# A change to a kernel

A Trainium2 kernel in raw Bass. Each change is traced through the code before it is run; then its result is given, and at the end why.

## The inputs

From the reference program:

~~~python
kernel_name = 'mk_decoder_postln_d2_seqx_r4_0d7c41'
~~~

The reference program's inputs, by name, type and shape:

~~~text
x: float32 [4, 512, 256]
ctx_1024: float32 [4, 1601, 256]
mask_BxS2_bk0: bool [4, 1601]
L0_attn_Wqkv: float32 [256, 768]
L0_attn_bqkv: float32 [768]
L0_attn_Wout: float32 [256, 256]
L0_attn_bout: float32 [256]
L0_attn_omega: float32 [2, 16, 16, 32]
L0_attn_quad_nodes: float32 [2]
L0_attn_quad_weights: float32 [2]
L0_xattn_W: float32 [256, 512]
L0_xattn_b: float32 [256]
L0_ffn_Wr: float32 [256, 8]
L0_ffn_br: float32 [8]
L0_ffn_ln_g: float32 [256]
L0_ffn_ln_b: float32 [256]
L0_ffn_W1: float32 [8, 256, 1024]
L0_ffn_b1: float32 [8, 1024]
L0_ffn_W2: float32 [8, 1024, 256]
L0_ffn_b2: float32 [8, 256]
L1_attn_in_proj_weight: float32 [3072, 256]
L1_attn_in_proj_bias: float32 [3072]
L1_attn_out_proj_weight: float32 [256, 1024]
L1_attn_out_proj_bias: float32 [256]
L1_xattn_kv_gate: float32 []
L1_xattn_gamma_media: float32 [256]
L1_xattn_beta_media: float32 [256]
L1_xattn_gamma_lat: float32 [256]
L1_xattn_beta_lat: float32 [256]
L1_xattn_Wq: float32 [256, 512]
L1_xattn_Wk: float32 [256, 512]
L1_xattn_Wv: float32 [256, 512]
L1_xattn_Wout: float32 [512, 256]
L1_ffn_gate_w: float32 [256, 8]
L1_ffn_w1: float32 [8, 256, 1024]
L1_ffn_b1: float32 [8, 1024]
L1_ffn_w2: float32 [8, 1024, 256]
L1_ffn_b2: float32 [8, 256]
~~~

## The kernel

This version passes the check below. Parts that the changes do not touch are left out, as marked.

~~~python
from contextlib import ExitStack
import numpy as np
import concourse.bass as bass
from concourse import mybir
F32 = mybir.dt.float32
F32R = mybir.dt.float32r
I32 = mybir.dt.int32
U32 = mybir.dt.uint32
U8 = mybir.dt.uint8
ALU = mybir.AluOpType
ACT = mybir.ActivationFunctionType
AX_X = mybir.AxisListType.X
P = 128
B, S, D = 4, 512, 256
KD = D // P
J = S // P
T = B * J
LN_EPS = 1e-5
E, F = 8, 1024
# ... lines 20 to 25 left out
def layer0_attention(nc, sc, g):
    ctx = ExitStack()
    numbers = g["a_sems"] = []
    with ctx:
        def sb(name, shape, dt=F32):
            return ctx.enter_context(nc.sbuf_tensor("a_" + name, shape, dt))
        def sem(name):
            s = ctx.enter_context(nc.semaphore("a_" + name))
            numbers.append(s.num)
            return s
# ... lines 36 to 77 left out
        mv = sb("mv", [P, 4, 2])
        ve = sb("ve", [P, 4])
        rs = sb("rs", [P, 4])
# ... lines 81 to 110 left out
        def uses(g_, place):
            b, s = g_ // J + 1, g_ % J
            made = []
# ... lines 114 to 197 left out
        def _(pool):
            n = [0]
            def link(ins):
                n[0] += 1
                ins.then_inc(pchain, 1)
                pool.wait_ge(pchain, n[0])
# ... lines 204 to 208 left out
            nc.gpsimd.tensor_scalar(fscale[:, 3:4], nodes[:, 0:1], 0.0, 2.0, ALU.max, ALU.mult).then_inc(consts, 1)
            nc.gpsimd.tensor_scalar(fscale[:, 1:2], nodes[:, 0:1], -1.0, None, ALU.mult).then_inc(consts, 1)
            nc.gpsimd.tensor_scalar(fscale[:, 2:3], nodes[:, 1:2], 0.0, 1.0 / M0, ALU.max, ALU.mult).then_inc(consts, 1)
            pool.wait_ge(consts, 5)
            nc.gpsimd.tensor_tensor(fscale[:, 0:1], fscale[:, 3:4], g["half"][:], ALU.pow).then_inc(consts, 1)
            def square(t):
# ... lines 215 to 217 left out
                nc.gpsimd.tensor_tensor(sq[:, t % 2, :], qk[:, t % J, :], qk[:, t % J, :], ALU.mult).then_inc(squared, 1)
            def scale(t):
# ... lines 220 to 223 left out
            def residual_input(b):
# ... lines 225 to 227 left out
                nc.gpsimd.tensor_tensor(x, x, bout[:, None, :].to_broadcast([P, J, D]), ALU.add).then_inc(xres_ready, 1)
            def rstd(i, t, mv_ready, ready):
                at = 2 * i + t % 2
                pool.wait_ge(mv_ready, t + 1)
                link(nc.gpsimd.tensor_scalar(ve[:, at:at + 1], mv[:, at, 1:2], LN_EPS, None, ALU.add))
                nc.gpsimd.tensor_tensor(rs[:, at:at + 1], ve[:, at:at + 1], g["mhalf"][:], ALU.pow).then_inc(ready, 1)
# ... lines 234 to 258 left out
        def _(act):
# ... lines 260 to 292 left out
            def turned(dst):
                turns[0] += 1
                act.wait_ge(turn_done, turns[0])
                nc.scalar.copy(dst[:], PS[:, TURN, 0:D].rearrange("p (k n) -> p k n", k=KD)).then_inc(turn_moved, 1)
# ... lines 297 to 315 left out
        def _(dve):
            n = [0]
            wides, outs = [0], [0]
            def token(ins):
                n[0] += 1
                ins.then_inc(chain, 1)
                return n[0]
            def link(ins):
                dve.wait_ge(chain, token(ins))
            def mean(b, k):
# ... lines 326 to 329 left out
                nc.vector.reduce_sum(csum[:, k:k + 1], ctxT[:], AX_X).then_inc(mean_ready, 1)
# ... lines 331 to 359 left out
            def clip(use):
# ... lines 361 to 370 left out
                nc.vector.tensor_scalar(dst, dst, fscale[:, 2:3], None, ALU.mult).then_inc(q_ready, 1)
# ... lines 372 to 405 left out
            def statistics(i, t, r, ready):
                at = 2 * i + t % 2
                link(nc.vector.bn_stats(bn[:, at, :], r))
                nc.vector.bn_aggr(mv[:, at, :], bn[:, at, :]).then_inc(ready, 1)
            def first_residual(t):
# ... lines 411 to 416 left out
                nc.vector.tensor_tensor(r, PS[:, OUT, 0:D], X[:, t, :], ALU.add).then_inc(out_read, 1)
                dve.wait_ge(out_read, outs[0])
                statistics(0, t, r, mv1_ready)
            def second_residual(t):
# ... lines 421 to 426 left out
                nc.vector.tensor_tensor(r, PS[:, OUT, 0:D], x1pb[:, t % 2, :], ALU.add).then_inc(out_read, 1)
                dve.wait_ge(out_read, outs[0])
                statistics(1, t, r, mv2_ready)
            def first_norm(t):
# ... lines 431 to 435 left out
                nc.vector.tensor_scalar(x1[:, t % 2, :], r1[:, t % 2, :], mv[:, at, 0:1], rs[:, at:at + 1],
                                        ALU.subtract, ALU.mult).then_inc(x1_ready, 1)
            def second_norm(t):
                dve.wait_ge(rs2_ready, t + 1)
                at = 2 + t % 2
                nc.vector.tensor_scalar(X[:, t, :], r2[:, t % 2, :], mv[:, at, 0:1], rs[:, at:at + 1],
                                        ALU.subtract, ALU.mult).then_inc(x2_ready, 1)
            def logits(t):
                outs[0] += 1
                dve.wait_ge(out_done, outs[0])
                nc.vector.tensor_tensor(LG[:, t, :], PS[:, OUT, 0:E], brt[:], ALU.add).then_inc(out_read, 1)
            def context(b):
                outs[0] += 1
                dve.wait_ge(out_done, outs[0])
                nc.vector.tensor_tensor(pb[:, b % 2, :], PS[:, OUT, 0:D], bx[:], ALU.add).then_inc(out_read, 1)
# ... lines 451 to 497 left out
        def _(pe):
            turns, wides, outs = [0], [0], [0]
            def fill(use):
# ... lines 501 to 515 left out
                elif kind == "f":
# ... lines 517 to 520 left out
                    half, at = p // 4, slice(64 * (p % 4 // 2), 64 * (p % 4 // 2) + 64)
# ... lines 522 to 531 left out
            def scores(t, k):
                b, first, pair = t // J, t % J // 2 * 2, 4 * (t % 2)
# ... lines 534 to 551 left out
            def weigh(t):
                b, first, pair = t // J, t % J // 2 * 2, 4 * (t % 2)
                later = first > 0
                if t >= 1:
                    pe.wait_ge(av_moved, t)
                if later:
                    pe.wait_ge(wide_read, WIDE_USE["S", b] + 1)
                pe.wait_ge(zeroed, 3)
                pe.wait_ge(masked, 2 * ROUNDS * (t + 1))
                for h in range(2):
                    def out(i, c):
                        return PS[32 * i:32 * i + HW0, AV, 2 * P * h + c:2 * P * (h + 1)]
                    for i in range(4):
                        nc.tensor.matmul(out(i, 0), v1[:, b % 2, first, 2 * (pair + i) + h, :], even[:, h, i, :],
                                         start=True, stop=False)
                    if later:
                        for i in range(4):
                            nc.tensor.matmul(out(i, 0), state[:, pair + i, h, :],
                                             qfT[:, b % 2, pair + i, first * P:(first + 2) * P], start=False, stop=False)
                    for i in range(4):
                        mm = nc.tensor.matmul(out(i, P), v1[:, b % 2, first + 1, 2 * (pair + i) + h, :], odd[:, h, i, :],
                                              start=False, stop=True)
                mm.then_inc(av_done, 1)
# ... lines 575 to 667 left out
        def sb(name, shape, dt=F32):
            return ctx.enter_context(nc.sbuf_tensor("f%d_%s" % (layer, name), shape, dt))
        def sem(name):
            return ctx.enter_context(nc.semaphore("f%d_%s" % (layer, name)))
# ... lines 672 to 688 left out
def dispatch(nc, g, layer, slot, tile_expert, gates, load_expert, b1, b2, b_loaded):
# ... lines 690 to 695 left out
    with ctx:
        def sb(name, shape, dt=F32):
            return ctx.enter_context(nc.sbuf_tensor("d%d_%s" % (layer, name), shape, dt))
        def sem(name):
            return ctx.enter_context(nc.semaphore("d%d_%s" % (layer, name)))
        before = sb("before", [P, P])
# ... lines 702 to 720 left out
        at = sb("at", [P, TC, E])
# ... lines 722 to 727 left out
        stats_ready, rs_ready, xn_done, xn_ready = sem("stats_ready"), sem("rs_ready"), sem("xn_done"), sem("xn_ready")
        if layer == 0:
# ... lines 730 to 733 left out
            mv = sb("mv", [P, T, 2])
            rs = sb("rs", [P, T])
# ... lines 736 to 747 left out
        def _(pool):
# ... lines 749 to 759 left out
            if layer == 0:
                pool.wait_ge(stats_ready, T)
                nc.gpsimd.tensor_scalar(rs[:], mv[:, :, 1], LN_EPS, None, ALU.add).then_inc(rs_ready, 1)
                pool.wait_ge(rs_ready, 1)
                nc.gpsimd.tensor_tensor(rs[:], rs[:], g["mhalf"][:].to_broadcast([P, T]), ALU.pow).then_inc(rs_ready, 1)
# ... lines 765 to 775 left out
        def _(act):
            act.wait_ge(ex_in, 1)
            if C == 1:
                nc.scalar.activation(ex[:], ex[:], ACT.Exp).then_inc(ex_done, 1)
            else:
                nc.scalar.activation(gd[:], gd[:], ACT.Exp).then_inc(ex_done, 1)
        @block.vector
        def _(dve):
            n = [0]
            def link(ins):
                n[0] += 1
                ins.then_inc(chain, 1)
                dve.wait_ge(chain, n[0])
            dve.wait_ge(consts, 6)
            link(nc.vector.tensor_scalar(less[:], iotaf[:, 0:E], -100.0, None, ALU.add))
            for c in range(C):
                src = LG if c == 0 else lg2
                link(nc.vector.reduce_max(top[:, c, :], src[:], AX_X))
                link(nc.vector.tensor_tensor(eq[:], src[:], top[:, c, :, None].to_broadcast([P, T, E]), ALU.is_equal))
                link(nc.vector.tensor_scalar(cand[:], eq[:], -100.0, None, ALU.mult))
                link(nc.vector.tensor_tensor(cand[:], cand[:], iotaf[:, None, 0:E].to_broadcast([P, T, E]), ALU.add))
                link(nc.vector.tensor_reduce(low[:], cand[:], AX_X, ALU.min))
                ins = nc.vector.tensor_tensor(oh[:, :, c, :], less[:, None, :].to_broadcast([P, T, E]),
                                              low[:, :, None].to_broadcast([P, T, E]), ALU.is_equal)
                if c < C - 1:
                    link(ins)
                    link(nc.vector.tensor_scalar(lg2[:], oh[:, :, c, :], -1e30, None, ALU.mult))
                    link(nc.vector.tensor_tensor(lg2[:], lg2[:], LG[:], ALU.add))
                else:
                    ins.then_inc(oh_ready, 1)
            if C == 1:
                nc.vector.tensor_tensor(ex[:], LG[:], top[:, 0, :, None].to_broadcast([P, T, E]),
# ... lines 808 to 810 left out
            if layer == 0:
                for t in range(T):
                    nc.vector.bn_stats(bn[:, t, :], X[:, t, :]).then_inc(bchain, 1)
                for t in range(T):
                    dve.wait_ge(bchain, t + 1)
                    nc.vector.bn_aggr(mv[:, t, :], bn[:, t, :]).then_inc(stats_ready, 1)
            dve.wait_ge(ex_done, 1)
            if C == 1:
                link(nc.vector.reduce_sum(gd[:], ex[:], AX_X))
                link(nc.vector.reciprocal(gates[:, :, 0], gd[:]))
            else:
                link(nc.vector.tensor_scalar(low[:], gd[:], 1.0, None, ALU.add))
                link(nc.vector.reciprocal(gates[:, :, 0], low[:]))
                link(nc.vector.tensor_tensor(gates[:, :, 1], gates[:, :, 0], gd[:], ALU.mult))
# ... lines 825 to 828 left out
            link(nc.vector.tensor_tensor_scan(flat(cum), flat(again), flat(tot), 0.0, ALU.mult, ALU.add))
            link(nc.vector.tensor_scalar(slotf[:, 0:T], iotaf[:, 0:T], float(P), None, ALU.mult))
            link(nc.vector.tensor_tensor(more[:], cum[:, :, TC - 1:TC].to_broadcast([P, E, T]),
                                         slotf[:, None, 0:T].to_broadcast([P, E, T]), ALU.is_gt))
            link(nc.vector.reduce_sum(ntile[:], more[:], AX_X))
            link(nc.vector.tensor_tensor_scan(tend[:], ones[:, 0:E], ntile[:], 0.0, ALU.mult, ALU.add))
            link(nc.vector.tensor_tensor(row0[:], tend[:], ntile[:], ALU.subtract))
            link(nc.vector.tensor_scalar(row0[:], row0[:], float(P), None, ALU.mult))
            link(nc.vector.tensor_tensor(base[:], cum[:], tot[:], ALU.subtract))
            link(nc.vector.tensor_tensor(base[:], base[:], row0[:, :, None].to_broadcast([P, E, TC]), ALU.add))
            link(nc.vector.tensor_tensor(at[:], PS[:, 0, 0:TC * E].rearrange("p (n e) -> p n e", e=E),
                                         base[:].rearrange("p e n -> p n e"), ALU.add))
            link(nc.vector.tensor_tensor(at[:], at[:], oh[:].rearrange("p t c e -> p (t c) e"), ALU.mult))
            link(nc.vector.reduce_sum(slotf[:], at[:], AX_X))
            nc.vector.tensor_copy(slot[:], slotf[:]).then_inc(slot_ready, 1)
            if layer == 0:
                dve.wait_ge(rs_ready, 2)
                dve.wait_ge(ln_loaded, 32)
                for t in range(T):
                    link(nc.vector.tensor_scalar(xn[:, t, :], X[:, t, :], mv[:, t, 0:1], rs[:, t:t + 1],
                                                 ALU.subtract, ALU.mult))
                    link(nc.vector.tensor_tensor(xn[:, t, :], xn[:, t, :], lng[:], ALU.mult))
                    nc.vector.tensor_tensor(xn[:, t, :], xn[:, t, :], lnb[:], ALU.add).then_inc(xn_ready, 1)
            link(nc.vector.tensor_tensor(past[:], iotaf[:, :, None].to_broadcast([P, NT + 2, E]),
                                         tend[:, None, :].to_broadcast([P, NT + 2, E]), ALU.is_ge))
            link(nc.vector.reduce_sum(tef[:], past[:], AX_X))
# ... lines 855 to 863 left out
def multiply(nc, g, layer, w1, w2, b1, b2, tile_expert, load_expert, w_loaded, b_loaded):
# ... lines 865 to 871 left out
    with ctx:
        def sb(name, shape, dt=F32):
            return ctx.enter_context(nc.sbuf_tensor("m%d_%s" % (layer, name), shape, dt))
        def sem(name):
            return ctx.enter_context(nc.semaphore("m%d_%s" % (layer, name)))
        own = sb("own", [P, KD * F])
# ... lines 878 to 883 left out
        own_ready = sem("own_ready")
# ... lines 885 to 916 left out
        def _(pe):
# ... lines 918 to 924 left out
            def hidden(i):
                pe.wait_ge(own_ready, i + 1)
# ... lines 927 to 929 left out
                for c in range(KF):
                    for k in range(KD):
                        mm = nc.tensor.matmul(PS[:, HB + 2 * (i % 2) + c // 4, (c % 4) * P:(c % 4 + 1) * P],
                                              own[:, k * F + c * P:k * F + (c + 1) * P], xT[:, i % 2, k, :],
# ... lines 934 to 957 left out
        def activate(eng, i, e):
# ... lines 959 to 961 left out
            for c in range(KF):
                src = PS[:, HB + 2 * (i % 2) + c // 4, (c % 4) * P:(c % 4 + 1) * P]
                bias = b1[:, bass.ds(e * KF + c, 1)]
                if layer == 0:
                    ins = nc.vector.tensor_scalar(hT[:, i % 2, c, :], src, bias, 0.0, ALU.add, ALU.max)
# ... lines 967 to 970 left out
        def _(act):
            def turned(i):
                act.wait_ge(xT_done, i + 1)
                if i >= 2:
                    act.wait_ge(h_done, i - 1)
                nc.scalar.copy(xT[:, i % 2], PS[:, XB + i % 2, 0:D].rearrange("p (k n) -> p k n", k=KD)).then_inc(xT_ready, 1)
            act.wait_ge(b_loaded, 32)
            turned(0)
            turned(1)
            for i in range(NT):
                if i + 2 < NT:
                    turned(i + 2)
# ... lines 983 to 985 left out
        def _(dve):
            def fetch(i):
# ... lines 988 to 992 left out
                nc.vector.tensor_copy(own[:], w1[:, bass.ds(e * (KD * F), KD * F)]).then_inc(own_ready, 1)
            dve.wait_ge(b_loaded, 32)
            fetch(0)
            for i in range(NT + 1):
# ... lines 997 to 1000 left out
                if i >= 1:
# ... lines 1002 to 1005 left out
                    nc.vector.tensor_tensor(y[:, (i - 1) % 2, :], PS[:, YB + (i - 1) % 2, 0:D], b2[:, bass.ds(e * D, D)], ALU.add)\
                        .then_inc(y_ready, 1)
def collect(nc, g, layer, slot, gates, room):
# ... lines 1009 to 1013 left out
    with ctx:
        def sb(name, shape, dt=F32):
            return ctx.enter_context(nc.sbuf_tensor("c%d_%s" % (layer, name), shape, dt))
        def sem(name):
            return ctx.enter_context(nc.semaphore("c%d_%s" % (layer, name)))
        yg = room[:, 0:T * C * D].rearrange("p (t c d) -> p t c d", t=T, c=C)
        bn, mv, ve, rs = sb("bn", [P, T, 6]), sb("mv", [P, T, 2]), sb("ve", [P, T]), sb("rs", [P, T])
        gathered = [sem("gathered%d" % i) for i in range(T // GROUP)]
        chain, stats_ready, rs_ready = sem("chain"), sem("stats_ready"), sem("rs_ready")
# ... lines 1023 to 1026 left out
        def _(sp):
            if layer == 1:
                for q in range(T // GROUP):
                    sp.wait_ge(x_ready, q + 1)
                    at = slice(q * GROUP, (q + 1) * GROUP)
# ... lines 1032 to 1034 left out
        def _(pool):
            for q in range(T // GROUP + LAG):
# ... lines 1037 to 1041 left out
                if q >= LAG:
                    at = slice((q - LAG) * GROUP, (q - LAG + 1) * GROUP)
                    pool.wait_ge(stats_ready, q - LAG + 1)
                    nc.gpsimd.tensor_scalar(ve[:, at], mv[:, at, 1], LN_EPS, None, ALU.add).then_inc(ve_ready, 1)
                    pool.wait_ge(ve_ready, q - LAG + 1)
                    nc.gpsimd.tensor_tensor(rs[:, at], ve[:, at], g["mhalf"][:].to_broadcast([P, GROUP]), ALU.pow)\
                        .then_inc(rs_ready, 1)
        @block.vector
        def _(dve):
            n = [0]
            def link(ins):
                n[0] += 1
                ins.then_inc(chain, 1)
                dve.wait_ge(chain, n[0])
            for q in range(T // GROUP + LAG):
                if q < T // GROUP:
                    dve.wait_ge(gathered[q], 16 * GROUP * C)
                    tiles = range(q * GROUP, (q + 1) * GROUP)
                    for c in range(C):
                        for t in tiles:
                            ins = nc.vector.scalar_tensor_tensor(X[:, t, :], yg[:, t, c, :], gates[:, t, c:c + 1],
                                                                 X[:, t, :], ALU.mult, ALU.add)
# ... lines 1064 to 1067 left out
                    for t in tiles:
                        ins = nc.vector.bn_aggr(mv[:, t, :], bn[:, t, :])
                    ins.then_inc(stats_ready, 1)
                if q >= LAG:
                    dve.wait_ge(rs_ready, q - LAG + 1)
                    for t in range((q - LAG) * GROUP, (q - LAG + 1) * GROUP):
                        ins = nc.vector.tensor_scalar(X[:, t, :], X[:, t, :], mv[:, t, 0:1], rs[:, t:t + 1],
                                                      ALU.subtract, ALU.mult)
# ... lines 1076 to 1078 left out
H1, HD1 = 16, 64
P1 = H1 * HD1
NB1 = 3 * P1 + D
BF16 = mybir.dt.bfloat16
def layer1_weights(nc, ctx, g):
    w = g["l1_w"] = ctx.enter_context(nc.sbuf_tensor("l1_w", [P, KD, 3 * P1], F32))
# ... lines 1085 to 1089 left out
    def prepare(pool, chain):
        whole = w[0:1].rearrange("p k n -> p (k n)")[:, 0:NB1]
        first = w[0:1].rearrange("p k n -> p (k n)")[:, NB1:NB1 + NB1 // 2].bitcast(BF16)
        n = [0]
        def link(ins):
            n[0] += 1
            ins.then_inc(chain, 1)
            pool.wait_ge(chain, n[0])
        pool.dma_start(whole, g["L1_attn_b"][0:1, :]).then_inc(b_loaded, 16)
        pool.wait_ge(g["consts"], g["n_consts"])
        link(nc.gpsimd.tensor_copy(ones3[:], g["ones"][0:3, :]))
        pool.wait_ge(b_loaded, 16)
        for i in range(3):
            if i >= 1:
                pool.wait_ge(sent, 16 * i)
            link(nc.gpsimd.tensor_copy(first, whole))
            pool.dma_start(bias[i:i + 1, :], first).then_inc(sent, 16)
            if i < 2:
                link(nc.gpsimd.tensor_tensor(whole, whole, first, ALU.subtract))
        pool.wait_ge(sent, 48)
        for k in range(KD):
            for part in range(3):
                at = slice(part * P1, (part + 1) * P1)
                pool.dma_start(w[:, k, at], g["L1_attn_w"][:, k, at]).then_inc(loaded, 16)
        g["l1_loads"] = 3 * KD
    g["l1_prepare"] = prepare
def layer1_attention(nc, top, g):
    ctx = ExitStack()
    with ctx:
        def sb(name, shape, dt=F32):
            return ctx.enter_context(nc.sbuf_tensor("l1_" + name, shape, dt))
        def sem(name):
            return ctx.enter_context(nc.semaphore("l1_" + name))
        PS, X, ident = g["PS"], g["X"], g["ident"]
        w, w_loaded = g["l1_w"], g["l1_loaded"]
        wo = sb("wo", [P, KF, D])
        wo_loaded = sem("wo_loaded")
        RING, PB, OB = 4, 4, 6
        bias, ones3, bias_sent = g["l1_bias"], g["l1_ones3"], g["l1_bias_sent"]
# ... lines 1129 to 1137 stand in the diff
        r = sb("r", [P, B, D])
        bn, mv, ve, rs = sb("bn", [P, B, 6]), sb("mv", [P, B, 2]), sb("ve", [P, B]), sb("rs", [P, B])
# ... lines 1140 to 1146 stand in the diff
        TURNED = B // 2
        CHUNKS = [(s, n) for s in range(B) for n in range(4)] + [(s, n) for s in range(B) for n in (4, 5)]
        USES = TURNED + len(CHUNKS)
        QK = TURNED + 4 * B
        PAIRS = sorted(((s, t) for s in range(B) for t in range(B)), key=max)
        POOL_PAIRS = (2, 5, 8, 11, 14)
        NP = len(POOL_PAIRS)
        def tile(s, grp):
            return X[:, s * J + grp, :]
        def heads(grp, s, part):
# ... lines 1157 to 1169 stand in the diff
            g["clear"](sp, 1)
        @block.gpsimd
        def _(pool):
            for grp in range(J):
# ... lines 1174 to 1188 stand in the diff
            def move(grp, u):
                n = grp * USES + u
                act.wait_ge(ring_done, n + 1)
                if u < TURNED:
                    dst = xT[:, 2 * u:2 * u + 2].rearrange("p s k n -> p (s k n)")
                else:
                    s, m = CHUNKS[u - TURNED]
                    dst = qkv[:, grp % 2, s, m * 512:(m + 1) * 512]
                    if grp >= 2 and u == TURNED:
                        act.wait_ge(o_ready, (grp - 1) * B)
# ... lines 1199 to 1215 stand in the diff
                n = grp * B + s
                act.wait_ge(oT_done, n + 1)
                if n >= 2:
                    act.wait_ge(proj_done, n - 1)
                nc.scalar.copy(oT[:, s % 2].rearrange("p c n -> p (c n)"),
# ... lines 1221 to 1241 stand in the diff
            def token(ins):
                n[0] += 1
                ins.then_inc(chain, 1)
                return n[0]
# ... lines 1246 to 1261 stand in the diff
                s, t = PAIRS[i]
# ... lines 1263 to 1317 stand in the diff
            def fill(grp, u):
                n = grp * USES + u
                if n >= RING:
                    pe.wait_ge(ring_free, n - RING + 1)
                bank = PS[:, n % RING, :]
                if u < TURNED:
                    for i in range(2):
                        for k in range(KD):
                            mm = nc.tensor.transpose(bank[:, (i * KD + k) * P:(i * KD + k + 1) * P],
                                                     tile(2 * u + i, grp)[:, k * P:(k + 1) * P], ident[:])
                else:
                    s, m = CHUNKS[u - TURNED]
                    if u == TURNED:
                        pe.wait_ge(ring_free, grp * USES + TURNED)
                    at = slice(m * 512, (m + 1) * 512)
                    nc.tensor.matmul(bank, ones3[:], bias[:, at], start=True, stop=False)
                    for k in range(KD):
                        mm = nc.tensor.matmul(bank, xT[:, s, k, :], w[:, k, at], start=False, stop=(k == KD - 1))
                mm.then_inc(ring_done, 1)
            def turn_out(grp, s):
                n = grp * B + s
                pe.wait_ge(o_ready, n + 1)
                if n >= 1:
                    pe.wait_ge(oT_ready, n)
                for c in range(KF):
                    mm = nc.tensor.transpose(PS[:, OB + c // 4, (c % 4) * P:(c % 4 + 1) * P],
                                             o[:, s, c * P:(c + 1) * P], ident[:])
                mm.then_inc(oT_done, 1)
            def project(grp, s):
# ... lines 1347 to 1352 left out
                nc.tensor.matmul(out, ones3[:], bias[:, 3 * P1:NB1], start=True, stop=False)
                for c in range(KF):
                    mm = nc.tensor.matmul(out, oT[:, s % 2, c, :], wo[:, c, :], start=False, stop=(c == KF - 1))
                mm.then_inc(proj_done, 1)
            pe.wait_ge(w_loaded, 16 * g["l1_loads"])
            pe.wait_ge(bias_sent, 48)
            for u in range(USES):
                fill(0, u)
            for grp in range(J):
                if grp + 1 < J:
                    for u in range(USES):
# ... lines 1364 to 1372 left out
def layer1_cross(nc, top, g):
# ... lines 1374 to 1386 left out
    NPC = len(PIECES)
# ... lines 1388 to 1392 left out
    with ctx:
        def sb(name, shape, dt=F32):
            return ctx.enter_context(nc.sbuf_tensor("x_" + name, shape, dt))
        def sem(name):
            return ctx.enter_context(nc.semaphore("x_" + name))
# ... lines 1398 to 1406 left out
        NS = CT + J
        bn, mv, ve, rs = sb("bn", [P, NS, 6]), sb("mv", [P, NS, 2]), sb("ve", [P, NS]), sb("rs", [P, NS])
# ... lines 1409 to 1426 left out
        stats_ready, eps_added, rs_ready, ln_ready = sem("stats_ready"), sem("eps_added"), sem("rs_ready"), sem("ln_ready")
# ... lines 1428 to 1432 left out
        summed, av_done, o_ready = sem("summed"), sem("av_done"), sem("o_ready")
# ... lines 1434 to 1444 left out
        def uses(s, gi):
            made = []
            if s == -1:
                if gi == 0:
                    for i in range(len(CGROUPS)):
                        made += turns(0, i)
                    made += [("q", 0, 0)] + [("K", 0, 0, c) for c in range(NG)]
                return made
            b, i = s // UB, s % UB
            p = i // 2
            if exists(s):
                if i % 2 == 0:
                    made += [("K", b, p, NG - 1)] if gi == 0 and s > 0 else []
                    made.append(("V", b, p, gi))
                else:
                    nb, np_ = (b, p + 1) if p + 1 < PAIRS_X else (b + 1, 0)
                    if nb < B:
                        made.append(("K", nb, np_, gi - 1) if gi >= 1 else ("q", nb, np_))
                at = (i - TURN_SLOT) * NG + gi
                if b + 1 < B and 0 <= at < KD * len(CGROUPS):
                    made.append(("N", b + 1) + divmod(at, KD))
            if b >= 1:
                if i == 2 and gi in (2, 4):
                    made.append(("O", b - 1, gi // 2 - 1))
                if i in (4, 5) and gi in (1, 3):
                    made.append(("x" if gi == 1 else "L", b - 1, i - 4))
            return made
# ... lines 1472 to 1500 left out
        def key_cols(c):
            return slice(EDGES[c] * P, EDGES[c + 1] * P)
        def piece_of(t):
            return next(k for k, (lo, hi) in enumerate(PIECES) if lo <= t < hi)
        def scores_at(u, t):
            k = piece_of(t)
            first = 2 * ((u * NPC + k) % 2)
            at = t - PIECES[k][0]
            return first, slice(at * QN, (at + 1) * QN)
# ... lines 1510 to 1533 left out
        def _(pool):
            def rstd(b):
                pool.wait_ge(stats_ready, b + 1)
                nc.gpsimd.tensor_scalar(ve[:], mv[:, :, 1], LN_EPS, None, ALU.add).then_inc(eps_added, 1)
                pool.wait_ge(eps_added, b + 1)
                nc.gpsimd.tensor_tensor(rs[:], ve[:], g["mhalf"][:].to_broadcast([P, NS]), ALU.pow).then_inc(rs_ready, 1)
            def rstd_out(b):
                pool.wait_ge(mv2_ready, J * (b + 1))
                nc.gpsimd.tensor_scalar(ve2[:], mv2[:, :, 1], LN_EPS, None, ALU.add).then_inc(eps2_added, 1)
                pool.wait_ge(eps2_added, b + 1)
                nc.gpsimd.tensor_tensor(rs2[:], ve2[:], g["mhalf"][:].to_broadcast([P, J]), ALU.pow).then_inc(rs2_ready, 1)
            nc.gpsimd.memset(mv[:, CT - 1, :], 1.0).then_inc(consts, 1)
            nc.gpsimd.memset(kvT[:, :, :, KEYS:KT * P], 0.0).then_inc(consts, 1)
            def add_up(u, k):
# ... lines 1548 to 1551 left out
                if k < 7:
                    first = tile[:, 0:2, :] if k == 0 else total2[:]
                    ins = nc.gpsimd.tensor_tensor(total2[:], first, tile[:, 2 * k + 2:2 * k + 4, :], ALU.add)
                elif k == 7:
                    if u >= 1:
                        pool.wait_ge(av_done, u * NG)
                    ins = nc.gpsimd.tensor_tensor(total[:], total2[:, 0, :], total2[:, 1, :], ALU.add)
                else:
                    ins = nc.gpsimd.tensor_tensor(total[:], total[:], tile[:, KT - 1, :], ALU.add)
                ins.then_inc(summed, 1)
            rstd(0)
            for s in SLOTS:
                b, i = s // UB, s % UB
                for gi in range(NG):
                    if s >= 0 and i == 3 and gi == 0 and b + 1 < B:
                        rstd(b + 1)
                    if s >= 0 and i == 3 and gi == 0 and b >= 1:
                        rstd_out(b - 1)
                    for u, ks_ in ((s - 2, {0: (4, 5), 1: (6, 7, 8)}), (s - 1, {1: (0,), 2: (1, 2), 3: (3,)})):
                        if exists(u) and u < UNITS - 1:
                            for k in ks_.get(gi, ()):
                                add_up(u, k)
        @block.scalar
        def _(act):
            def move(use):
                act.wait_ge(ring_done, USE[use] + 1)
                src = bank(use)
                if use[0] == "N":
# ... lines 1580 to 1586 left out
                    ins = nc.scalar.activation(dst, src[:, 0:wd], ACT.Identity, bias=cols[:, at + KD + k:at + KD + k + 1],
                                               scale=cols[:, at + k:at + k + 1])
# ... lines 1589 to 1597 left out
                else:
                    _, b, half = use
                    if (b, half) > (0, 0):
                        act.wait_ge(ring_done, USE[("L", b - 1, 1) if half == 0 else ("L", b, 0)] + 1)
                    ins = nc.scalar.copy(x5T[:].rearrange("p j k n -> p (j k n)"), src)
                ins.then_inc(moved, 1)
            def exponent(u, c):
                act.wait_ge(lowered, u * NPC + LOWERED[c])
                p_ = pt[:, u % 2, EDGES[c]:EDGES[c + 1], :]
                nc.scalar.activation(p_, p_, ACT.Exp).then_inc(exp_done, 1)
            act.wait_ge(w_loaded, 16 * 6)
            act.wait_ge(mask_ready, 1)
            for s in SLOTS:
                for gi in range(NG):
# ... lines 1612 to 1618 left out
                    if exists(s):
                        b = s // UB
                        for t in TILES[gi]:
# ... lines 1622 to 1625 left out
                            first, half = scores_at(s, t)
                            nc.scalar.activation(pt[:, s % 2, t, :].rearrange("p (h n) -> p h n", h=2),
                                                 PS[:, first:first + 2, half], ACT.Identity,
# ... lines 1629 to 1632 left out
        def _(dve):
            n = [0]
            def token(ins):
                n[0] += 1
                ins.then_inc(chain, 1)
                return n[0]
            def link(ins):
                dve.wait_ge(chain, token(ins))
            def stats(b, i):
# ... lines 1642 to 1644 left out
                return token(nc.vector.bn_stats(bn[0:np_, i, :], src))
            def aggregate(b, i, after):
                _, _, np_ = source(b, i)
                dve.wait_ge(chain, after)
                ins = nc.vector.bn_aggr(mv[0:np_, i, :], bn[0:np_, i, :])
                if i == NS - 1:
                    ins.then_inc(stats_ready, 1)
            def normalise(b, i):
                src, dst, np_ = source(b, i)
                if i == 0:
                    dve.wait_ge(rs_ready, b + 1)
                nc.vector.tensor_scalar(dst, src, mv[0:np_, i, 0:1], rs[0:np_, i:i + 1], ALU.subtract, ALU.mult)\
                    .then_inc(ln_ready, 1)
            def gate(b):
                dve.wait_ge(moved, MOVED[last_turn(b)])
                for k in range(KD):
                    ins = nc.vector.tensor_scalar(kvT[:, b % 2, k, S2:KEYS], latT[:, k, :], cols[:, 4 * KD:4 * KD + 1], None, ALU.mult)
                ins.then_inc(gated, 1)
            def taken(use):
                src = bank(use)
                dve.wait_ge(ring_done, USE[use] + 1)
                if use[0] == "O":
                    _, b, half = use
                    for i in range(2):
                        j = 2 * half + i
                        x = X[:, b * J + j, :]
                        ins = nc.vector.tensor_tensor(x, src[:, i * D:(i + 1) * D], x, ALU.add)
                        if i == 0:
                            first = token(ins)
                    ins.then_inc(read, 1)
                    for i in range(2):
                        j = 2 * half + i
                        if i == 0:
                            dve.wait_ge(chain, first)
# ... lines 1679 to 1682 left out
                else:
                    first = use[1] * J + 2 * use[2]
                    nc.vector.tensor_copy(LG[:, first:first + 2, :], src[:, 0:2 * E].rearrange("p (j e) -> p j e", e=E))\
# ... lines 1686 to 1702 left out
            def high(u):
                dve.wait_ge(t_done, u + 1)
                nc.vector.reduce_max(nm[:, u % 2, :], PS[:, MB, :].rearrange("p (j n) -> p j n", n=P), AX_X).then_inc(nm_ready, 1)
# ... lines 1706 to 1712 left out
            def weighted(u):
# ... lines 1714 to 1718 left out
                nc.vector.tensor_tensor(o[:, p, hq * QN:(hq + 1) * QN], PS[:, AVB, 0:QN], rb[:], ALU.mult).then_inc(o_ready, 1)
            dve.wait_ge(mask_loaded, 16)
            nc.vector.tensor_scalar(maskf[:], mask8[:], -1e30, None, ALU.mult).then_inc(mask_ready, 1)
# ... lines 1722 to 1770 left out
        def _(pe):
            def fill(use):
# ... lines 1773 to 1807 left out
                elif kind == "O":
                    _, b, half = use
                    pe.wait_ge(o_ready, (b + 1) * UB)
# ... lines 1811 to 1815 left out
                elif kind == "x":
                    _, b, half = use
                    pe.wait_ge(x5_ready, b * J + 2 * half + 2)
# ... lines 1819 to 1831 left out
            for s in SLOTS:
                for gi in range(NG):
                    def weigh(u):
                        b, p, hq = unit(u)
                        pe.wait_ge(exp_done, u * NG + gi + 1)
                        if gi == 0 and u >= 1:
                            pe.wait_ge(o_ready, u)
                        released(pe, ("V", b, p, gi))
                        for t in TILES[gi]:
                            for h in range(2):
                                mm = nc.tensor.matmul(PS[h * HDX:(h + 1) * HDX, AVB, 0:QN],
                                                      vs[:, p % 2, t, h * HDX:(h + 1) * HDX],
                                                      pt[:, u % 2, t, h * QN:(h + 1) * QN],
                                                      start=(t == 0), stop=False)
                        if u == UNITS - 1:
                            for t in TILES[gi]:
                                for h in range(2):
                                    mm = nc.tensor.matmul(PS[h * HDX:(h + 1) * HDX, AVB, QN:2 * QN], ones[:, 0:HDX],
                                                          pt[:, u % 2, t, h * QN:(h + 1) * QN], start=False, stop=(t == KT - 1))
                        elif gi == NG - 1:
                            pe.wait_ge(summed, (u + 1) * SUMS)
                            for h in range(2):
                                mm = nc.tensor.matmul(PS[h * HDX:(h + 1) * HDX, AVB, QN:2 * QN], ones[:, 0:HDX],
                                                      total[:, h * QN:(h + 1) * QN], start=False, stop=True)
                        mm.then_inc(av_done, 1)
                    def scores():
# ... lines 1858 to 1860 left out
                        for t in TILES[gi]:
# ... lines 1862 to 1865 left out
                            first, half = scores_at(s, t)
# ... lines 1867 to 1872 left out
                    def turned(u):
                        pe.wait_ge(s_most, u * KT + KT)
                        if u >= 1:
                            pe.wait_ge(lowered, u * NPC)
                        for j in range(SPAN // P):
                            mm = nc.tensor.transpose(PS[:, MB, j * P:(j + 1) * P], most[:, j * P:(j + 1) * P], ident[:])
                        mm.then_inc(t_done, 1)
# ... lines 1880 to 1933 left out
def constants(nc, ctx, g):
    sb = lambda name, shape, dt=F32: ctx.enter_context(nc.sbuf_tensor(name, shape, dt))
# ... lines 1936 to 1940 left out
    g["half"] = sb("half", [P, 1])
    g["mhalf"] = sb("mhalf", [P, 1])
# ... lines 1943 to 1947 left out
    def clear(eng, layer):
        n = tiles_of(layer + 1) + 2
        eng.wait_ge(g["consts"], g["n_consts"])
        eng.dma_start(g["xs%d" % layer].rearrange("(n p) d -> p n d", p=P),
                      zeros[:, None, :].to_broadcast([P, n, D])).then_inc(g["xs_cleared"], 16)
# ... lines 1953 to 1957 left out
    with nc.Block() as block:
        @block.gpsimd
        def _(pool):
            pool.memset(g["ident"][:], 0.0).then_inc(g["consts"], 1)
            pool.memset(g["ones"][:], 1.0).then_inc(g["consts"], 1)
            pool.memset(g["half"][:], 0.5).then_inc(g["consts"], 1)
            pool.memset(g["mhalf"][:], -0.5).then_inc(g["consts"], 1)
# ... lines 1965 to 2028 left out
~~~

## The check

Each version is built for the chip and then run in the instruction-level simulator with its race detector on. The run must end, and the outputs must be finite and agree with the reference within bounds. A version can fail by a data race, a semaphore race, a deadlock, NaN or inf, wrong values, a read of memory that it has not written, or a refusal by the build. The simulator fills memory that was never written with NaN and refuses most reads of bytes that still belong to an earlier tile. The race detector takes semaphore waits and drains, with what follows from them, as order. Queue order serves between TensorE's matmuls and transposes, except in the row-tile case below; on another engine it does not order a compute instruction's write after an earlier compute instruction's read, whatever the distance. It also counts as data races, when nothing orders them, two engines on one PSUM bank and 32-partition quadrant, reads included; two matmuls from different row tiles of one tiling mode into one bank and quadrant; and two Pool instructions in which different Q7 cores both read or both write the same 16 partitions, the cores being counted from each operand's start partition. A wait on an engine's compute instruction covers its earlier compute instructions. Most reads of SBUF or PSUM bytes last written under another tensor's name are refused, padding included.

## Change 1, to the kernel above

~~~diff
--- before.py
+++ after.py
@@ -1129,9 +1129,9 @@
         xT = sb("xT", [P, B, KD, P])
         qkv = sb("qkv", [P, 2, B, 3 * P1])
         prod = sb("prod", [P, 2, P1])
-        pp = sb("pp", [P, 1, P1])
+        pp = sb("pp", [P, P1])
         wp = sb("wp", [P, 2, P1])
-        sc = sb("sc", [P, B, B, H1])
+        sc = sb("sc", [P, 2, B, B, H1])
         mx = sb("mx", [P, B, H1])
         o = sb("o", [P, B, P1])
         oT = sb("oT", [P, 2, KF, P])
@@ -1140,7 +1140,7 @@
         chain = sem("chain")
         ring_done, ring_free = sem("ring_done"), sem("ring_free")
         pp_ready, pp_used, sc_ready, ex_ready, attn_ready = sem("pp_ready"), sem("pp_used"), sem("sc_ready"), sem("ex_ready"), sem("attn_ready")
-        wp_ready, third_added, o_ready = sem("wp_ready"), sem("third_added"), sem("o_ready")
+        own_ready, wp_ready, third_added, o_ready = sem("own_ready"), sem("wp_ready"), sem("third_added"), sem("o_ready")
         oT_done, oT_ready, proj_done = sem("oT_done"), sem("oT_ready"), sem("proj_done")
         r_ready, mv_ready, rs_ready, x_ready = sem("r_ready"), sem("mv_ready"), sem("rs_ready"), sem("x_ready")
         block = ctx.enter_context(nc.Block())
@@ -1157,13 +1157,15 @@
             return qkv[:, grp % 2, s, part * P1:(part + 1) * P1].rearrange("p (h d) -> p h d", d=HD1)
         def by_head(a):
             return a.rearrange("p (h d) -> p h d", d=HD1)
-        def share(s, t):
-            return sc[:, s, t, :, None].to_broadcast([P, H1, HD1])
+        def share(grp, s, t):
+            return sc[:, grp % 2, s, t, :, None].to_broadcast([P, H1, HD1])
         def rstd(pool, grp):
-            pool.wait_ge(mv_ready, (grp + 1) * B)
-            nc.gpsimd.tensor_scalar(ve[:], mv[:, :, 1], LN_EPS, None, ALU.add).then_inc(rs_ready, 1)
-            pool.wait_ge(rs_ready, 2 * grp + 1)
-            nc.gpsimd.tensor_tensor(rs[:], ve[:], g["mhalf"][:].to_broadcast([P, B]), ALU.pow).then_inc(rs_ready, 1)
+            for half in range(2):
+                n, at = 2 * grp + half, slice(2 * half, 2 * half + 2)
+                pool.wait_ge(mv_ready, 2 * n + 2)
+                nc.gpsimd.tensor_scalar(ve[:, at], mv[:, at, 1], LN_EPS, None, ALU.add).then_inc(rs_ready, 1)
+                pool.wait_ge(rs_ready, 2 * n + 1)
+                nc.gpsimd.tensor_tensor(rs[:, at], ve[:, at], g["mhalf"][:].to_broadcast([P, 2]), ALU.pow).then_inc(rs_ready, 1)
         @block.sync
         def _(sp):
             sp.dma_start(wo[:], g["L1_attn_wo"]).then_inc(wo_loaded, 16)
@@ -1174,15 +1176,12 @@
                 for k, i in enumerate(POOL_PAIRS):
                     s, t = PAIRS[i]
                     pool.wait_ge(ring_free, grp * USES + TURNED + 4 * (max(s, t) + 1))
-                    if k == 0:
-                        if grp >= 1:
-                            pool.wait_ge(pp_used, grp * NP)
-                    else:
+                    if grp * NP + k >= 1:
                         pool.wait_ge(pp_used, grp * NP + k)
-                    nc.gpsimd.tensor_tensor(by_head(pp[:, 0, :]), heads(grp, s, 0), heads(grp, t, 1), ALU.mult)\
-                        .then_inc(pp_ready, 1)
-                if grp >= 1:
-                    rstd(pool, grp - 1)
+                    nc.gpsimd.tensor_tensor(by_head(pp[:]), heads(grp, s, 0), heads(grp, t, 1), ALU.mult).then_inc(pp_ready, 1)
+                    if k == 0 and grp >= 2:
+                        rstd(pool, grp - 2)
+            rstd(pool, J - 2)
             rstd(pool, J - 1)
         @block.scalar
         def _(act):
@@ -1199,17 +1198,15 @@
                 nc.scalar.copy(dst, PS[:, n % RING, :]).then_inc(ring_free, 1)
             def weigh(grp, part):
                 s, t, q = part // 8, 2 + part // 4 % 2, part % 4
-                if q == 0:
-                    if part == 0:
-                        act.wait_ge(attn_ready, grp + 1)
-                        if grp >= 1:
-                            act.wait_ge(o_ready, grp * B)
-                    if s >= 1:
-                        act.wait_ge(third_added if t == 2 else o_ready, grp * B + s)
+                if part == 0:
+                    act.wait_ge(attn_ready, grp + 1)
+                    act.wait_ge(ring_free, (grp + 1) * USES)
+                if q == 0 and grp + s >= 1:
+                    act.wait_ge(third_added if t == 2 else o_ready, grp * B + s)
                 for h in range(4 * q, 4 * q + 4):
                     ins = nc.scalar.activation(wp[:, t % 2, h * HD1:(h + 1) * HD1],
                                                qkv[:, grp % 2, t, 2 * P1 + h * HD1:2 * P1 + (h + 1) * HD1],
-                                               ACT.Copy, scale=sc[:, s, t, h:h + 1])
+                                               ACT.Copy, scale=sc[:, grp % 2, s, t, h:h + 1])
                 if q == 3:
                     ins.then_inc(wp_ready, 1)
             def turned(grp, s):
@@ -1221,21 +1218,32 @@
                                PS[:, OB:OB + 2, :].rearrange("p b n -> p (b n)")).then_inc(oT_ready, 1)
             for u in range(USES):
                 move(0, u)
-            EXP_AT = (3, 9, 9, 3)
+            def weigh_to(grp, made, end):
+                for part in range(made, end):
+                    weigh(grp, part)
+                return max(made, end)
             for grp in range(J):
                 made = 0
-                for u in range(USES):
-                    if grp + 1 < J:
+                if grp >= 1:
+                    turned(grp - 1, 0)
+                    act.wait_ge(sc_ready, grp + 1)
+                    nc.scalar.activation(sc[:, grp % 2], sc[:, grp % 2], ACT.Exp, scale=HD1 ** -0.5).then_inc(ex_ready, 1)
+                    for s in range(1, B):
+                        turned(grp - 1, s)
+                        made = weigh_to(grp, made, 4 * s)
+                if grp + 1 < J:
+                    for u in range(USES):
                         move(grp + 1, u)
-                    if u == EXP_AT[grp]:
-                        act.wait_ge(sc_ready, grp + 1)
-                        nc.scalar.activation(sc[:], sc[:], ACT.Exp, scale=HD1 ** -0.5).then_inc(ex_ready, 1)
-                    if u > EXP_AT[grp]:
-                        while made < 32 and made < 32 * (u - EXP_AT[grp]) / (USES - 1 - EXP_AT[grp]):
-                            weigh(grp, made)
-                            made += 1
-                for s in range(B):
-                    turned(grp, s)
+                        if grp == 0 and u == 2:
+                            act.wait_ge(sc_ready, 1)
+                            nc.scalar.activation(sc[:, 0], sc[:, 0], ACT.Exp, scale=HD1 ** -0.5).then_inc(ex_ready, 1)
+                        if grp >= 1 or u >= 3:
+                            made = weigh_to(grp, made, min(made + 2, 16 if u < 6 else 24 if u < 10 else 32))
+            for s in range(B):
+                while made < min(32, 8 * s + 16):
+                    weigh(J - 1, made)
+                    made += 1
+                turned(J - 1, s)
         @block.vector
         def _(dve):
             n = [0]
@@ -1246,16 +1254,15 @@
             def link(ins):
                 dve.wait_ge(chain, token(ins))
             def residual(grp, s):
-                if s == 0:
-                    dve.wait_ge(proj_done, (grp + 1) * B)
+                dve.wait_ge(proj_done, grp * B + s // 2 * 2 + 2)
                 nc.vector.tensor_tensor(r[:, s, :], PS[:, PB + s // 2, (s % 2) * D:(s % 2 + 1) * D], tile(s, grp), ALU.add)\
                     .then_inc(r_ready, 1)
                 dve.wait_ge(r_ready, grp * B + s + 1)
                 link(nc.vector.bn_stats(bn[:, s, :], r[:, s, :]))
                 nc.vector.bn_aggr(mv[:, s, :], bn[:, s, :]).then_inc(mv_ready, 1)
-            def norm(grp):
-                dve.wait_ge(rs_ready, 2 * grp + 2)
-                for s in range(B):
+            def norm(grp, half):
+                dve.wait_ge(rs_ready, 4 * grp + 2 * half + 2)
+                for s in (2 * half, 2 * half + 1):
                     nc.vector.tensor_scalar(tile(s, grp), r[:, s, :], mv[:, s, 0:1], rs[:, s:s + 1],
                                             ALU.subtract, ALU.mult).then_inc(x_ready, 1)
             def score(grp, i, product):
@@ -1263,55 +1270,75 @@
                 if i in POOL_PAIRS:
                     k = POOL_PAIRS.index(i)
                     dve.wait_ge(pp_ready, grp * NP + k + 1)
-                    nc.vector.reduce_sum(sc[:, s, t, :], by_head(pp[:, 0, :]), AX_X).then_inc(pp_used, 1)
+                    nc.vector.reduce_sum(sc[:, grp % 2, s, t, :], by_head(pp[:]), AX_X).then_inc(pp_used, 1)
                 else:
                     dve.wait_ge(chain, product)
-                    token(nc.vector.reduce_sum(sc[:, s, t, :], by_head(prod[:, own(i) % 2, :]), AX_X))
+                    token(nc.vector.reduce_sum(sc[:, grp % 2, s, t, :], by_head(prod[:, own(i) % 2, :]), AX_X))
             def own(i):
                 return i - sum(p < i for p in POOL_PAIRS)
+            def first_two(grp, s):
+                if grp >= 1:
+                    dve.wait_ge(oT_done, (grp - 1) * B + s + 1)
+                link(nc.vector.tensor_tensor(by_head(o[:, s, :]), heads(grp, 0, 2), share(grp, s, 0), ALU.mult))
+                link(nc.vector.tensor_tensor(by_head(prod[:, s % 2, :]), heads(grp, 1, 2), share(grp, s, 1), ALU.mult))
+                nc.vector.tensor_tensor(o[:, s, :], o[:, s, :], prod[:, s % 2, :], ALU.add).then_inc(own_ready, 1)
+            def add(grp, s, t):
+                m = grp * B + s
+                dve.wait_ge(wp_ready, 2 * m + t - 1)
+                dve.wait_ge(own_ready if t == 2 else third_added, m + 1)
+                nc.vector.tensor_tensor(o[:, s, :], o[:, s, :], wp[:, t % 2, :], ALU.add)\
+                    .then_inc(third_added if t == 2 else o_ready, 1)
             for grp in range(J):
                 product = {}
                 for i in range(B * B + 1):
+                    for m in {0: (0, 1), 1: (2, 3), 3: (4,), 4: (5,), 6: (6,), 8: (7,)}.get(i, ()) if grp >= 1 else ():
+                        add(grp - 1, m // 2, 2 + m % 2)
                     if i < B * B and i not in POOL_PAIRS:
                         if own(i) >= 2:
                             dve.wait_ge(chain, n[0])
                         s, t = PAIRS[i]
                         dve.wait_ge(ring_free, grp * USES + TURNED + 4 * (max(s, t) + 1))
+                        if grp >= 1 and own(i) < 2:
+                            dve.wait_ge(own_ready, grp * B)
                         product[i] = token(nc.vector.tensor_tensor(
                             by_head(prod[:, own(i) % 2, :]), heads(grp, s, 0), heads(grp, t, 1), ALU.mult))
                     if i >= 1:
                         score(grp, i - 1, product.get(i - 1))
-                    if grp >= 1 and i in (4, 5, 6, 7):
-                        residual(grp - 1, i - 4)
-                if grp >= 1:
-                    norm(grp - 1)
+                    if grp >= 2 and i in (5, 9):
+                        norm(grp - 2, i // 8)
                 dve.wait_ge(chain, n[0])
                 dve.wait_ge(pp_used, (grp + 1) * NP)
-                link(nc.vector.reduce_max(mx[:], sc[:].rearrange("p s t h -> p s h t"), AX_X))
-                nc.vector.tensor_tensor(sc[:], sc[:], mx[:, :, None, :].to_broadcast([P, B, B, H1]),
+                now = sc[:, grp % 2]
+                link(nc.vector.reduce_max(mx[:], now.rearrange("p s t h -> p s h t"), AX_X))
+                nc.vector.tensor_tensor(now, now, mx[:, :, None, :].to_broadcast([P, B, B, H1]),
                                         ALU.subtract).then_inc(sc_ready, 1)
                 dve.wait_ge(ex_ready, grp + 1)
-                link(nc.vector.reduce_sum(mx[:], sc[:].rearrange("p s t h -> p s h t"), AX_X))
+                link(nc.vector.reduce_sum(mx[:], now.rearrange("p s t h -> p s h t"), AX_X))
                 link(nc.vector.reciprocal(mx[:], mx[:]))
-                nc.vector.tensor_tensor(sc[:], sc[:], mx[:, :, None, :].to_broadcast([P, B, B, H1]), ALU.mult)\
+                nc.vector.tensor_tensor(now, now, mx[:, :, None, :].to_broadcast([P, B, B, H1]), ALU.mult)\
                     .then_inc(attn_ready, 1)
                 dve.wait_ge(attn_ready, grp + 1)
                 dve.wait_ge(ring_free, (grp + 1) * USES)
                 for s in range(B):
-                    at = grp * 2 * B + 2 * s
-                    if grp >= 1:
-                        dve.wait_ge(oT_done, (grp - 1) * B + s + 1)
-                    first = token(nc.vector.tensor_tensor(by_head(o[:, s, :]), heads(grp, 0, 2), share(s, 0), ALU.mult))
-                    link(nc.vector.tensor_tensor(by_head(prod[:, 0, :]), heads(grp, 1, 2), share(s, 1), ALU.mult))
-                    link(nc.vector.tensor_tensor(o[:, s, :], o[:, s, :], prod[:, 0, :], ALU.add))
-                    dve.wait_ge(wp_ready, at + 1)
-                    nc.vector.tensor_tensor(o[:, s, :], o[:, s, :], wp[:, 0, :], ALU.add).then_inc(third_added, 1)
-                    dve.wait_ge(third_added, grp * B + s + 1)
-                    dve.wait_ge(wp_ready, at + 2)
-                    nc.vector.tensor_tensor(o[:, s, :], o[:, s, :], wp[:, 1, :], ALU.add).then_inc(o_ready, 1)
-            for s in range(B):
-                residual(J - 1, s)
-            norm(J - 1)
+                    first_two(grp, s)
+                    if grp == J - 1 and s >= 2:
+                        add(grp, s - 2, 2)
+                        add(grp, s - 2, 3)
+                if grp >= 1:
+                    for s in range(B):
+                        residual(grp - 1, s)
+            last = J - 1
+            add(last, 2, 2)
+            add(last, 2, 3)
+            norm(last - 1, 0)
+            norm(last - 1, 1)
+            add(last, 3, 2)
+            add(last, 3, 3)
+            for half in range(2):
+                for s in (2 * half, 2 * half + 1):
+                    residual(last, s)
+            for half in range(2):
+                norm(last, half)
             dve.wait_ge(x_ready, J * B)
         @block.tensor
         def _(pe):
~~~

### Trace

1. The hunks in order.
 - Allocations: `pp` becomes [P, P1]; `sc` gains a two-deep group axis.
 - `own_ready` is a new semaphore.
 - `share` takes `grp`; `rstd` works in halves, four `rs_ready` increments per group.
 - Pool: the `pp_used` guard is rewritten; `rstd(grp - 2)` follows k == 0, and two calls end the queue.
 - ACT: `weigh` guards change and `sc` is slotted; the schedule of `move`, `Exp`, `weigh`, `turned` is rebuilt.
 - DVE: `residual` waits per pair, `norm` per half; `first_two` and `add` replace the old sum; the adds of a group run in the next group's loop, and the tail is rewritten.

2. Constants. J = B = 4, TURNED = 2, CHUNKS = 24, USES = 26. V chunks are u = 18..25. PAIRS sorted by max: (0,0), (0,1), (1,0), (1,1), then five with max 2 and seven with max 3. `sc` grows from 1 KiB to 2 KiB per partition, and `pp` keeps its size. The total cannot be formed. New slices such as `ve[:, at]` with `to_broadcast([P, 2])` have the form `collect` uses; `now` has the four dimensions that the old `sc[:]` had.

3. Group 0, ACT against DVE: does the late `add` deadlock? ACT does moves of group 1 up to u = 2, then waits `sc_ready` 1. DVE scoring of group 0 needs `ring_free` at most 18, and all 26 were moved. `Exp` gives `ex_ready`, DVE gives `attn_ready` and runs `first_two(0, 0..3)`, so `own_ready` is 4. ACT weighs two parts per use from u = 3, so parts 0..7 are done at u = 6. Part 8 (u = 7) needs `third_added` 1. DVE in group 1, i = 0, begins with `add(0,0,2)`, needing `wp_ready` 1, and `add(0,0,3)`, needing 2; both exist. Part 12 needs `o_ready` 1, present.

4. Continuing group 1. DVE product i = 0 needs `ring_free` 32 (u = 5). At i = 1 the adds m = 2, 3 need parts 11 and 15 (u = 8, 10), which need only m = 0, 1. Part 16 (u = 11) needs `third_added` 2, given at i = 1. Adds m = 4 (i = 3) and m = 5 (i = 4) need parts 19 and 23 (u = 12, 14). The max-2 product at i = 4 needs 40 (u = 13). Part 24 (u = 15) needs m = 4; part 28 (u = 17) needs m = 5. Adds m = 6, 7 need parts 27, 31 (u = 16, 18). Each comes before what needs it. No cycle.

5. ACT group 1. `turned(0,0)`, then `sc_ready` 2, `Exp`, `turned(0,1)`, parts 0..3, `turned(0,2)`, parts 4..7, `turned(0,3)`, parts 8..11. Part 8 needs `third_added` 5, from `add(1,0,2)` in DVE group 2. DVE first runs `first_two(1,s)`, needing `oT_done` s + 1, and `residual(0,s)`, needing `proj_done` 2 and 4. `turn_out(0,3)` needs `oT_ready` 3, from `turned(0,2)`, and the last projection can need only `turned(0,3)`; all precede part 8. The PE lines that order `turn_out` and `project` (1364 to 1372) are left out; ACT still turns s in order.

6. The move loop then starts with made = 12: 14, 16, held at 16 through u = 5, then 18 at u = 6, 24 at u = 9, 32 at u = 13. Part 16 at u = 6 needs `third_added` 6 from i = 1; DVE passes i = 0 with `ring_free` 58, which is u = 5. Part 24 at u = 10 needs m = 4 at i = 3; product i = 1 needs 62, which is u = 9. Part 28 at u = 12 needs m = 5 at i = 4, whose add comes before that trip's product with `ring_free` 66 (u = 13). The score at i = 3 needs Pool's k = 0 at 62, issued before `rstd(0)`. The cap at 16 and 24 is what closes this; group 2 repeats it.

7. Slot reuse.
 - `wp`: a new t = 2 part waits `third_added >= grp * B + s`, t = 3 waits `o_ready`; each count means the previous reader ended.
 - `sc[:, 0]` in group 2: the ACT weights of group 0 read it, and DVE waited `wp_ready` 8 at i = 8 of group 1; `first_two`'s own reads are linked.
 - `qkv`: `move(grp, TURNED)` waits `o_ready >= (grp - 1) * B`, which implies all adds, hence all weighs, products and Pool's `pp_ready`.
 - `o`: `first_two` waits `oT_done`.

8. `prod`: `first_two` leaves its last read without a chain token. Does `first_two(s + 2)` overwrite it unordered? The two links of s + 1 wait on later DVE instructions, and a wait covers earlier ones. In the next loop, `own(i) < 2` waits `own_ready >= grp * B`. RAW on `o` is held by `own_ready` for t = 2 and `third_added` for t = 3. Ordered.

9. `rs_ready`: group g half h ends at 4g + 2h + 2, as `norm` waits. Could the half-1 `ve` increment stand in for the half-0 `pow`? Both are on Pool; the Trainium skill (GPSIMD engine) says each core starts N+1 only after its share of N and completion needs all eight cores, so completion of the later implies the earlier. RAW from `ve` to `rs` has the wait 2n + 1.

10. Reuse of `r`, `mv`, `rs`, `ve`. `residual(1)` comes after `norm(0, 1)` at i = 9 and later chain waits. `norm` waited `rs_ready`, so Pool's reads of `mv` and `ve` ended. Pool's next `rstd` waits `mv_ready` from after those norms. At the tail, `norm(2)` is followed by `add(3,3,2)` and a wait on its `third_added` 16 in `add(3,3,3)`, before `residual(3, 0)` rewrites `r`. That wait closes the DVE write after read.

11. Tail for deadlock. ACT group 3: parts 0..11 among the turns of group 2. Part 8 needs `third_added` 13, from `add(3,0,2)` after `first_two(3,2)`, which needs `oT_done` 11, so `oT_ready` 10, from `turned(2,1)`. Parts 12..15 precede `turned(3,0)` and need `o_ready` 13; `add(3,1,3)` takes them. Then `residual(2)` needs `proj_done` 10 and 12, reachable after `turned(2,3)`. Parts 16..23 need 14, then adds of s = 2, then parts 24..31 need 15, then adds of s = 3. `norm(2)` needs 10 and 12 from the closing `rstd(J - 2)`. `x_ready` reaches 16.

12. PSUM. `residual` of s reads bank 4 or 5 after both projections of that bank; the other pair writes the other bank. Reuse by the next group depends on the wait in `project`, lines 1347 to 1352, left out. With the last group, `o_ready` 13 and 14 now precede `residual(2)`, so an unseen reliance on `o_ready` alone would fail; a wait on `r_ready` would hold, and it makes no cycle since DVE reaches `residual(2)` without anything from `project(3, ...)`.

13. Weighing. Every printed buffer reuse and wait closes. The riskiest new access is the in-place sum on `o` with deferred adds against ACT's rewriting of `wp`, closed by `act.wait_ge(third_added if t == 2 else o_ready, grp * B + s)`. What remains open is the unprinted guard in `project`. The forecast is a pass.

Verdict before the run: it passes the check (chance of passing: 86 in 100).

### Result

The version passed the check. It also gave the right result on a Trainium2 chip.

## Why change 1 passed

A near version deadlocked:

~~~text
DeadlockException: Deadlock detected!
simulate(): machine quiescent with 52 timeline(s) still parked — deadlock:
  core 0 I-10256: parked on SemWait { wait: SyncWait { sync_type: semaphore, id: 190, ant_name: Some("l1_ring_free"), wait_mode: sem_ge_imm, wait_value: Some(62), wait_reg: None }, receive_overhead_ns: 11 }
  core 0 I-10966: parked on SemWait { wait: SyncWait { sync_type: semaphore, id: 190, ant_name: Some("l1_ring_free"), wait_mode: sem_ge_imm, wait_value: Some(62), wait_reg: None }, receive_overhead_ns: 29 }
[cut]
~~~

From that version to this one:

~~~diff
--- before.py
+++ after.py
@@ -1292,5 +1292,5 @@
                 product = {}
                 for i in range(B * B + 1):
-                    for m in {0: (0, 1), 1: (2,), 2: (3,), 3: (4,), 4: (5,), 6: (6,), 8: (7,)}.get(i, ()) if grp >= 1 else ():
+                    for m in {0: (0, 1), 1: (2, 3), 3: (4,), 4: (5,), 6: (6,), 8: (7,)}.get(i, ()) if grp >= 1 else ():
                         add(grp - 1, m // 2, 2 + m % 2)
                     if i < B * B and i not in POOL_PAIRS:
~~~

The schedule could most easily have broken where ACT's weights for one group run among the moves of the next. In group 1, ACT starts the moves with `made` = 12, is held at 16 through u = 5, then makes 16, 17 at u = 6, 18, 19 at u = 7 and 20, 21 at u = 8. Part 20 has s = 2, t = 3, so `act.wait_ge(third_added if t == 2 else o_ready, grp * B + s)` waits for `o_ready` 6. That comes from m = 3, `add(1, 1, 3)`, in DVE's group 2 loop.

The near version put m = 3 at i = 2, after the product of i = 1. That product waits for `ring_free` 2*26 + 2 + 8 = 62, which the move of u = 9 gives. ACT stands at u = 8 with 61, so each waits on the other. The message shows two instructions parked on `l1_ring_free` 62; that DVE product, Pool's first pair (1, 0) and TensorE's `fill(2, 13)` all wait for that value.

`1: (2, 3)` puts both adds before the product, behind only i = 0's wait for 58 (u = 5). The deciding rule is that an engine's queue stops at an unmet wait: the Trainium skill (PSUM — Partial Sum Buffer) says that the ScalarE, VectorE and GpSimdE queues are strict FIFO.

The trace in hindsight. The forecast was right. Step 6 traced the right place, group 1's weights against DVE's group 2 adds, but checked only parts 16, 24 and 28. Part 20, at u = 8, needing m = 3, is missing, and it is the one the near version hangs on.

Step 6 is false in "The cap at 16 and 24 is what closes this": 16 binds, but 24 is reached exactly at u = 9 by two parts a use and cuts nothing; part 20 is closed by `1: (2, 3)`.

Steps 5 and 12 leaned on left-out PE lines; the result settles the doubt about the guard in `project` for the simulator and the chip run made.

To carry over. When one engine's waits are interleaved by a table with another engine's paced work, check every part that has a wait, both t = 2 and t = 3, against the trip that feeds it and the `ring_free` wait standing before that trip.
